# Final layernorm sums of the FFN phase: accumulation of y and y² moved from Pool and per-chunk ones-matmuls to Vector adds, with one cross-partition reduction at the end

A Trainium2 kernel in raw Bass, reviewed for correctness before it was run.

## The reference

~~~python
import numpy as np
import jax
import jax.numpy as jnp
def _softmax(x, axis=-1):
    return jax.nn.softmax(x, axis=axis)
def _gelu(x):
    return jax.nn.gelu(x, approximate=True)
def _silu(x):
    return jax.nn.silu(x)
def _sigmoid(x):
    return jax.nn.sigmoid(x)
def _layernorm(x, axis=-1, eps=1e-05):
    m = jnp.mean(x, axis=axis, keepdims=True)
    v = jnp.var(x, axis=axis, keepdims=True)
    return (x - m) / jnp.sqrt(v + eps)
def _scatter_add(tgt, idx, src, axis=0):
    return tgt.at[idx].add(src)
def _segment_sum(src, seg, n):
    return jax.ops.segment_sum(src, seg, n)
kernel_name = 'mk_decoder_postln_d1_seqx_r4_f1f54d'
def setup_inputs(seed: int=0):
    np.random.seed(seed)
    _w = jnp.asarray
    def _rec_inputs():
        import jax
        import jax.numpy as jnp
        _rk = jax.random.key(seed)
        x = -0.000125 + 0.9999 * jax.random.normal(jax.random.fold_in(_rk, 1), (2, 512, 1024), jnp.float32)
        _lenS = 512 - jax.random.randint(jax.random.fold_in(_rk, 7), (2,), 0, max(1, 512 // 4) + 1, jnp.int32)
        _lenS2 = 1024 - jax.random.randint(jax.random.fold_in(_rk, 8), (2,), 0, max(1, 1024 // 4) + 1, jnp.int32)
        _ctx_4096P = jax.random.normal(jax.random.fold_in(_rk, 11), (2, 16, 1024), jnp.float32)
        _ctx_4096c = jax.random.dirichlet(jax.random.fold_in(_rk, 511), 0.3 * jnp.ones((16,), jnp.float32), (2, 1024))
        _ctx_4096t = jnp.einsum('bsk,bkd->bsd', _ctx_4096c, _ctx_4096P)
        _ctx_4096t = _ctx_4096t * jax.lax.rsqrt(jnp.mean(jnp.square(_ctx_4096t)) + 1e-12) * 0.953939
        ctx_4096 = -5.72187e-05 + 0.999849 * (_ctx_4096t + 0.3 * jax.random.normal(jax.random.fold_in(_rk, 611), (2, 1024, 1024), jnp.float32))
        return (x, ctx_4096)
    x, ctx_4096 = _rec_inputs()
    def _L0_attn_setup():
        import jax, jax.numpy as jnp
        import numpy as np
        BATCH, SEQ, HIDDEN = (2, 1024, 1024)
        HEADS, HEAD_DIM, BLOCK = (32, 128, 64)
        LAYER_IDX, N_LAYERS = (1, 32)
        EPS = 1e-05
        def _decays():
            base = 1.0 / 2.0 ** (8.0 / HEADS)
            exponent = jnp.arange(HEADS, dtype=jnp.float32) + 1.0
            factor = 1.0 - LAYER_IDX / (N_LAYERS - 1 + 1e-05) + 1e-05
            slope = (base ** exponent * factor)[:, None, None]
            r = jnp.arange(BLOCK, dtype=jnp.float32) + 1.0
            q_decay = jnp.exp(-slope * r[:, None])
            k_decay = jnp.exp(-slope * (BLOCK - r)[:, None])
            diff = r[:, None] - r[None, :]
            diag = slope[None] * diff[None, None]
            diag = jnp.where(diag >= 0, -diag, -jnp.inf)
            diag_decay = jnp.exp(diag)
            block_decay = jnp.exp(-slope * BLOCK)
            return (q_decay, k_decay, diag_decay, block_decay)
        key = jax.random.key(seed)
        ks = jax.random.split(key, 5)
        s = 0.02
        return {'hidden_states': jax.random.normal(ks[0], (BATCH, SEQ, HIDDEN), jnp.float32), 'qkv_w': jax.random.normal(ks[1], (3 * HEADS * HEAD_DIM, HIDDEN), jnp.float32) * s, 'out_w': jax.random.normal(ks[2], (HIDDEN, HEADS * HEAD_DIM), jnp.float32) * s, 'gate_w': jax.random.normal(ks[3], (HEADS * HEAD_DIM, HIDDEN), jnp.float32) * s, 'norm_w': jnp.ones((HEADS * HEAD_DIM,), jnp.float32)}
    _L0_attn_all = _L0_attn_setup()
    _L0_attn_in = {k: v for k, v in _L0_attn_all.items() if k in ('qkv_w', 'out_w', 'gate_w', 'norm_w')}
    del _L0_attn_all
    def _L0_xattn_setup():
        import jax, jax.numpy as jnp
        import numpy as np
        QMIN = 0.0
        QMAX = 255.0
        def fake_quant(x, scale, zp):
            s = scale.reshape(())
            z = zp.reshape(())
            q = jnp.clip(jnp.round(x / s + z), QMIN, QMAX)
            return (q - z) * s
        key = jax.random.key(seed)
        k1, k2 = jax.random.split(key)
        B, M, K, N = (4, 512, 1024, 1024)
        x1 = jax.random.normal(k1, (B, M, K), dtype=jnp.float32)
        x2 = jax.random.normal(k2, (B, K, N), dtype=jnp.float32)
        x1_scale = jnp.full((1,), 8.0 / 255.0, dtype=jnp.float32)
        x1_zp = jnp.full((1,), 128.0, dtype=jnp.float32)
        x2_scale = jnp.full((1,), 8.0 / 255.0, dtype=jnp.float32)
        x2_zp = jnp.full((1,), 128.0, dtype=jnp.float32)
        return {'x1': x1, 'x2': x2, 'x1_scale': x1_scale, 'x1_zp': x1_zp, 'x2_scale': x2_scale, 'x2_zp': x2_zp}
    _L0_xattn_all = _L0_xattn_setup()
    _L0_xattn_in = {k: v for k, v in _L0_xattn_all.items() if k in ('x1_scale', 'x1_zp', 'x2_scale', 'x2_zp')}
    del _L0_xattn_all
    def _L0_ffn_setup():
        import jax, jax.numpy as jnp
        import numpy as np
        B, L, H, Dh, M = (4, 512, 16, 64, 256)
        D = H * Dh
        key = jax.random.key(seed)
        kx, ku, kd, kp = jax.random.split(key, 4)
        x = jax.random.normal(kx, (B, L, D), dtype=jnp.float32)
        up = jax.random.normal(ku, (H, Dh, M), dtype=jnp.float32)
        down = jax.random.normal(kd, (H, M, Dh), dtype=jnp.float32)
        perm = jax.random.permutation(kp, D)
        return {'x': x, 'up': up, 'down': down, 'perm': perm}
    _L0_ffn_all = _L0_ffn_setup()
    _L0_ffn_in = {k: v for k, v in _L0_ffn_all.items() if k in ('up', 'down', 'perm')}
    del _L0_ffn_all
    return {'x': x, 'ctx_4096': ctx_4096, 'L0_attn_qkv_w': _L0_attn_in['qkv_w'], 'L0_attn_out_w': _L0_attn_in['out_w'], 'L0_attn_gate_w': _L0_attn_in['gate_w'], 'L0_attn_norm_w': _L0_attn_in['norm_w'], 'L0_xattn_x1_scale': _L0_xattn_in['x1_scale'], 'L0_xattn_x1_zp': _L0_xattn_in['x1_zp'], 'L0_xattn_x2_scale': _L0_xattn_in['x2_scale'], 'L0_xattn_x2_zp': _L0_xattn_in['x2_zp'], 'L0_ffn_up': _L0_ffn_in['up'], 'L0_ffn_down': _L0_ffn_in['down'], 'L0_ffn_perm': _L0_ffn_in['perm']}
def reference(x, ctx_4096, L0_attn_qkv_w, L0_attn_out_w, L0_attn_gate_w, L0_attn_norm_w, L0_xattn_x1_scale, L0_xattn_x1_zp, L0_xattn_x2_scale, L0_xattn_x2_zp, L0_ffn_up, L0_ffn_down, L0_ffn_perm):
    import jax
    import jax.numpy as jnp
    def _L0_attn_ref(hidden_states, qkv_w, out_w, gate_w, norm_w):
        import jax, jax.numpy as jnp
        import numpy as np
        BATCH, SEQ, HIDDEN = (2, 1024, 1024)
        HEADS, HEAD_DIM, BLOCK = (32, 128, 64)
        LAYER_IDX, N_LAYERS = (1, 32)
        EPS = 1e-05
        def _decays():
            base = 1.0 / 2.0 ** (8.0 / HEADS)
            exponent = jnp.arange(HEADS, dtype=jnp.float32) + 1.0
            factor = 1.0 - LAYER_IDX / (N_LAYERS - 1 + 1e-05) + 1e-05
            slope = (base ** exponent * factor)[:, None, None]
            r = jnp.arange(BLOCK, dtype=jnp.float32) + 1.0
            q_decay = jnp.exp(-slope * r[:, None])
            k_decay = jnp.exp(-slope * (BLOCK - r)[:, None])
            diff = r[:, None] - r[None, :]
            diag = slope[None] * diff[None, None]
            diag = jnp.where(diag >= 0, -diag, -jnp.inf)
            diag_decay = jnp.exp(diag)
            block_decay = jnp.exp(-slope * BLOCK)
            return (q_decay, k_decay, diag_decay, block_decay)
        b, s, _ = hidden_states.shape
        h, d, bs = (HEADS, HEAD_DIM, BLOCK)
        nb = s // bs
        q_decay, k_decay, diag_decay, block_decay = _decays()
        qkv = jax.nn.silu(hidden_states @ qkv_w.T)
        qkv = qkv.reshape(b, s, h, 3, d)
        q = jnp.moveaxis(qkv[:, :, :, 0], 2, 1)
        k = jnp.moveaxis(qkv[:, :, :, 1], 2, 1)
        v = jnp.moveaxis(qkv[:, :, :, 2], 2, 1)
        def to_blocks(x):
            return jnp.moveaxis(x.reshape(b, h, nb, bs, d), 2, 0)
        qb, kb, vb = (to_blocks(q), to_blocks(k), to_blocks(v))
        def step(kv, blk):
            cq, ck, cv = blk
            scores = jnp.einsum('bhnd,bhmd->bhnm', cq, ck) * diag_decay
            intra = jnp.einsum('bhnm,bhmd->bhnd', scores, cv)
            inter = jnp.einsum('bhnd,bhde->bhne', cq * q_decay, kv)
            kv_next = kv * block_decay + jnp.einsum('bhnd,bhne->bhde', ck * k_decay, cv)
            return (kv_next, intra + inter)
        kv0 = jnp.zeros((b, h, d, d), hidden_states.dtype)
        _, out_blocks = jax.lax.scan(step, kv0, (qb, kb, vb))
        attn = jnp.moveaxis(out_blocks, 0, 2)
        attn = attn.reshape(b, h, s, d).transpose(0, 2, 1, 3).reshape(b, s, h * d)
        xf = attn.astype(jnp.float32)
        xf = xf * jax.lax.rsqrt(jnp.mean(xf * xf, axis=-1, keepdims=True) + EPS)
        normed = norm_w * xf.astype(attn.dtype)
        gate = jax.nn.sigmoid(hidden_states @ gate_w.T)
        return gate * normed @ out_w.T
    def _L0_xattn_ref(x1, x2, x1_scale, x1_zp, x2_scale, x2_zp):
        import jax, jax.numpy as jnp
        import numpy as np
        QMIN = 0.0
        QMAX = 255.0
        def fake_quant(x, scale, zp):
            s = scale.reshape(())
            z = zp.reshape(())
            q = jnp.clip(jnp.round(x / s + z), QMIN, QMAX)
            return (q - z) * s
        q1 = fake_quant(x1, x1_scale, x1_zp)
        q2 = fake_quant(x2, x2_scale, x2_zp)
        return jnp.matmul(q1, q2)
    def _L0_ffn_ref(x, up, down, perm):
        import jax, jax.numpy as jnp
        import numpy as np
        B, L, H, Dh, M = (4, 512, 16, 64, 256)
        D = H * Dh
        b, l, Dm = x.shape
        h, d = (up.shape[0], up.shape[1])
        unperm = jnp.argsort(perm)
        t = x.reshape(b * l, Dm)
        t = t[:, perm]
        t = t.reshape(b * l, h, d)
        t = jnp.einsum('bhd,hdm->bhm', t, up)
        t = jax.nn.gelu(t, approximate=False)
        t = jnp.einsum('bhm,hmd->bhd', t, down)
        t = t.reshape(b * l, h * d)
        t = t[:, unperm]
        out = t.reshape(b, l, Dm)
        return out
    x = _layernorm(x + _L0_attn_ref(x, L0_attn_qkv_w, L0_attn_out_w, L0_attn_gate_w, L0_attn_norm_w), axis=-1)
    x = _layernorm(x + _L0_xattn_ref(x, ctx_4096, L0_xattn_x1_scale, L0_xattn_x1_zp, L0_xattn_x2_scale, L0_xattn_x2_zp), axis=-1)
    x = _layernorm(x + _L0_ffn_ref(x, L0_ffn_up, L0_ffn_down, L0_ffn_perm), axis=-1)
    return x
_drawn_inputs = setup_inputs
def setup_inputs(seed=0):
    import zlib
    import numpy as np
    out = dict(_drawn_inputs(seed))
    spreads = {'L0_attn_norm_w': (1.0, 0.2)}
    factors = {}
    for name, (base, spread) in spreads.items():
        noise = np.random.default_rng([zlib.crc32(name.encode()), seed]).standard_normal(out[name].shape)
        drawn = base * np.exp(spread * noise) if base else spread * noise
        out[name] = jnp.asarray(drawn.astype(out[name].dtype))
    for name, factor in factors.items():
        out[name] = (out[name] * factor).astype(out[name].dtype)
    return out
~~~

## The kernel before

This version passed the check below.

Parts that the change does not touch are left out, as marked.

~~~python
import concourse.bass as bass
from concourse import mybir
from contextlib import ExitStack
F32 = mybir.dt.float32
F16 = mybir.dt.float16
BF16 = mybir.dt.bfloat16
I32 = mybir.dt.int32
ALU = mybir.AluOpType
ACT = mybir.ActivationFunctionType
P = 128
B, S, D = 2, 512, 1024
KT = D // P
ST = S // P
H, HD = 32, 128
GH = 2
NG = H // GH
HT = S // 2
CTX = 1024
FH, FD, FM = 16, 64, 256
FP = FH * FD // P
HALF = 512
W_SCALE = 64.0
G_SCALE = 1.0 / 16.0
EPS = 1e-5
Q_MAX = 255.0
Q_MID = 128.0
ROUND = 1.5 * 2.0 ** 23
LAYER_IDX, N_LAYERS = 1, 32
NSTAGE = 5
NH = 8
POOL_SUMS = (0, 2, 4)
QT = KT // 2
BLK = QT * P
PRODUCTS = {1: (0, 0, 0), 2: (1, 1, 0), 3: (6, 3, 1), 4: (3, 6, 2), 5: (2, 2, 1), 6: (4, 4, 1), 7: (5, 5, 2)}
UNITS = (0, 1, 2, 3)
LATE_BLOCKS = (5, 1)
CTX_BLOCKS = (0, 4, 2, 6)
SPARE_BLOCK = 3
AHEAD = 2
LAG = 3
BEHIND = 3
STAGGER = (1, 1)
SCORE_GROUPS = ((0,), (1, 3), (2,))
S_OFF = {0: 0, 1: S, 3: 2 * S - P, 2: 2 * S}
N_SCORES = sum(S - P * j for j in range(ST))
SEMAPHORES = (
    ["const_in", "ones_set", "quant_set", "x_hi", "x_lo", "w_hi", "w_lo", "sig", "silu", "qkv_hi", "qkv_lo",
     "gate_sig", "score_mm", "decayed", "s_hi", "s_lo", "attend_mm", "sq", "gated", "g_hi", "g_lo", "ssq", "out_mm",
     "acc", "ctx_scaled", "ctx_clamped", "row_mm", "row", "norm_mm", "norm_var", "norm_eps", "norm_rstd",
     "resid", "stats", "aggr", "var_eps", "rstd", "shift", "normed", "q1_scaled", "q1_clamped", "q1_n", "q1_tmm",
     "q1_t", "rsum_mm", "rsum", "rowed", "x_mm", "x_acc", "t_mm", "t_copy", "ffn_in", "up_mm", "gelu", "down_mm", "y", "sum_act", "sum1", "sq_pool", "sum2", "sq_last", "total_mm", "mean", "mean2", "var", "var_c",
     "inv", "rs", "y_sub", "y_pool", "y_mul", "stored", "bits_set", "x_t1", "x_t3", "x_t2", "x_t4", "pair_sum",
     "prod_mm", "seeded", "p7_copied", "u3", "c22", "v_mm", "v_copied", "v_sub"]
    + ["stashed", "stash_out"] + [f"ctx_in{b}" for b in range(B)] + [f"pair_in{i}" for i in range(2)] + [f"v_turned{r}" for r in range(GH * 2)] + [f"v_late{b}" for b in range(B)] + [f"xm_in{i}" for i in range(4)]
    + [f"raw_in{i}" for i in range(NSTAGE)] + [f"raw_out{i}" for i in range(NSTAGE)]
    + [f"decay_in{i}" for i in range(2)]
    + [f"gathered{b}_{p}" for b in range(B) for p in range(FP)]
)
HELD = ("held", 0)
class Ring:
    def __init__(self, slots, free_at):
        self.slots, self.free_at, self.at = list(slots), free_at, 0
    def take(self):
        assert any(self.free_at[slot] is not HELD for slot in self.slots)
        while self.free_at[self.slots[self.at]] is HELD:
# ... lines 66 to 73 left out
class Plan:
    def __init__(self):
# ... lines 76 to 92 left out
        self.g_done, self.g_free = {}, [None, None]
        self.ssq_done, self.acc_done = ("ones_set", 1), {}
        self.ctx_done, self.stash = [None, None], None
        self.row_done, self.row_free = [None, None], [None, None]
        self.q1n_free, self.q1t_free = {}, {}
        self.x2_stored, self.x2_over = [[], []], [None, None]
        self.h_free, self.h_at = [None] * NH, 0
        self.sum_free = [[None, None], [None, None]]
        self.sq_last_free = [None, None]
        self.sqf_free = None
        self.all_up = [False, False]
    def tick(self, name, by=1):
        self.value[name] = self.value.get(name, 0) + by
        return name, self.value[name]
    def add(self, kind, **fields):
        fields["kind"] = kind
        self.steps.append(fields)
        return fields
    def load(self, b, s):
        i, slot, free = self.raw.take()
        self.add("load", b=b, s=s, slot=slot, free=free)
        return i, self.tick(f"raw_in{slot}", 16)
# ... lines 115 to 207 left out
    def gate_out(self, r):
# ... lines 209 to 211 left out
        self.release(place, self.gate_done[r // 2])
    def silu(self, done, place, sign, dst, dst_free):
        gi = self.sig_at % 2
        self.sig_at += 1
# ... lines 216 to 394 left out
    def rows_phase(self, b):
        tiles, at = [self.rows_tile(b, s) for s in range(ST)], 0
        while tiles:
# ... lines 398 to 402 left out
                except StopIteration:
                    tiles.remove(tile)
                yield
            at += 1
            if self.row_done[b] is None and at > 3:
                self.context_row(b)
                yield
    def ffn_phase(self, b):
        got, hs, ys, t_y = {}, {}, {}, {}
        to_sum, to_total, totals, done = [], [], [], []
        for p in range(FP):
            self.add("gather", b=b, p=p, stored=list(self.x2_stored[b]), over=self.x2_over[b])
            got[p] = self.tick(f"gathered{b}_{p}", 16)
            yield
        def up_half(p, mc):
            two = [self.ring.take() for _ in range(2)]
            st = self.add("up", b=b, p=p, mc=mc, banks=[t[1] for t in two], free=[t[2] for t in two], x=got[p],
                          w=self.ffn_w, mm=[self.tick("up_mm") for _ in range(2)], slots=[], h_free=[])
            for a in range(2):
                slot = self.h_at % NH
                self.h_at += 1
                st["slots"].append(slot)
                st["h_free"].append(self.h_free[slot])
                gelu = self.tick("gelu")
# ... lines 427 to 429 left out
        def down_half(p, mc):
# ... lines 431 to 434 left out
            for a in range(2):
                slot, gelu = hs.pop((p, a, mc))
                st["slots"].append(slot)
                st["h"].append(gelu)
                st["mm"] = self.tick("down_mm")
                self.h_free[slot] = [st["mm"]]
            if mc == 1:
                y = self.tick("y")
                self.ring.give(i, y)
                to_sum.append((p, y))
        def add_sums():
            if not to_sum:
                return
            p, y = to_sum.pop(0)
            free = self.sum_free[b]
            if p == POOL_SUMS[0]:
                self.add("sums_first", b=b, p=p, y=y, free1=free[0], free2=free[1])
                free[:] = self.tick("sum1"), self.tick("sum_act")
            elif p in POOL_SUMS:
                self.add("sums", b=b, p=p, y=y, sq_free=self.sqf_free, sq=self.tick("sq_pool"), free1=free[0], free2=free[1])
                free[:] = self.tick("sum1"), self.tick("sum2")
                self.sqf_free = free[1]
            else:
                i = p % 2 if p < FP - 1 else 0
                self.add("square", b=b, p=p, i=i, y=y, free=self.sq_last_free[i])
                to_total.append((i, p, y, self.tick("sq_last")))
        def total():
            if not to_total:
                return
            i, p, y, sq = to_total.pop(0)
            first, last = not totals, p == FP - 1
            if first:
                totals.extend(self.ring.take() for _ in range(2))
            self.add("total", b=b, p=p, i=i, y=y, sq=sq, first=first, last=last, banks=[t[1] for t in totals],
                     free=[t[2] for t in totals] if first else [None, None], sums=list(self.sum_free[b]))
            done[:] = self.tick("total_mm"), self.tick("total_mm")
            self.sq_last_free[i] = done[1]
        for n in range(2 * FP + LAG):
            if n < 2 * FP:
                up_half(n // 2, n % 2)
                yield
            self.all_up[b] = n >= 2 * FP
            add_sums()
            if n >= LAG:
                down_half((n - LAG) // 2, (n - LAG) % 2)
                total()
                yield
        add_sums()
        total()
        st = self.add("last_stats", b=b, banks=[t[1] for t in totals], sum1=done[0], sum2=done[1],
                      mean=self.tick("mean"), mean2=self.tick("mean2"), var=self.tick("var"), var_c=self.tick("var_c"),
                      inv=self.tick("inv"))
        rs = self.tick("rs")
        self.ring.give(totals[0][0], st["mean"])
        self.ring.give(totals[1][0], st["inv"])
        yield
        for p in range(FP + BEHIND):
            if p < FP:
                self.add("last_shift", b=b, p=p, mean=st["mean"])
                t_y[p] = self.tick("y_pool" if b == 0 else "y_sub")
            if p >= BEHIND:
# ... lines 496 to 669 left out
def final_part(plan):
# ... lines 671 to 736 left out
    plan.q1n_free.update({(1, i): max(plan.gate_free) for i in range(GH)})
    some(rows[0], 2)
    for j in range(8, 16):
        some(rows[0], 1)
        out(n, j)
        if j % 2:
            some(rows[1], (j - 8) // 2)
    plan.sum_free[0] = list(plan.sig_free)
    plan.sq_last_free[:] = plan.decay_free
    plan.sqf_free = plan.s7_free
    run((rows[0], 2), (rows[1], 1), until=lambda done: rows[0] in done)
    plan.ring = Ring(range(8), plan.bank_free)
    plan.h_free[:] = [[max(plan.v_hl_free), ("rowed", plan.value["rowed"])]] * 4 + [[plan.g_free[0]]] * 2 + [[plan.g_free[1]]] * 2
    ffn = [plan.ffn_phase(b) for b in range(B)]
    some(rows[1], 1)
    for _ in range(FP):
        next(ffn[0])
        next(rows[1])
    run((rows[1], 2), (ffn[0], 1), until=lambda done: rows[1] in done)
    plan.sum_free[1] = [plan.q1n_free[(0, 0)], plan.q1n_free[(0, 1)]]
    some(ffn[0], 3)
    some(ffn[1], FP)
    run((ffn[0], 1), until=lambda done: plan.all_up[0])
    run((ffn[0], 1), (ffn[1], 1), until=lambda done: ffn[0] in done)
# ... lines 761 to 766 left out
class Chip:
    def __init__(self, nc, stack, dram):
        def sb(name, shape, dt):
            return stack.enter_context(nc.sbuf_tensor(name, shape, dt))
        self.dram = dram
        self.sem = {n: stack.enter_context(nc.semaphore(n)) for n in SEMAPHORES}
# ... lines 773 to 797 left out
        self.small = sb("small", [P, B * ST, 8], F32)
        self.x2p = [a[:, :, :].rearrange("p t d -> p (t d)").rearrange("p (k s) -> p k s", k=KT) for a in self.acc]
        block = [self.xb[:, i].rearrange("p n k s -> p (n k s)") for i in range(7)]
        half = [[self.xb[:, i, :, :, b * HT:(b + 1) * HT].rearrange("p n k s -> p (n k) s") for i in range(7)]
                for b in range(B)]
        self.ctx_block = [[half[b][i].bitcast(BF16) for i in CTX_BLOCKS] for b in range(B)]
        self.ctx_q = [[self.ctx_block[b][k // 2][:, k % 2 * 4:k % 2 * 4 + 4] for k in range(KT)] for b in range(B)]
        ffn = self.wp[:, :, :, :, :].rearrange("p w n c m -> p (w n c m)").bitcast(F32)
        self.up_sb, self.down_sb = (ffn[:, i * 2 * D:(i + 1) * 2 * D] for i in range(2))
        self.vo_late = [half[0][i] for i in LATE_BLOCKS]
        raw_flat = self.raw_pair[:, :, :, :].rearrange("p w c m -> p (w c m)")
        self.raw = [raw_flat[:, i * D:(i + 1) * D] for i in range(4)]
        self.raw.append(self.sums_pair[:, 0:2].rearrange("p c m -> p (c m)"))
        self.sq32 = self.s7
        q_flat = self.units["q"][:, :, :, :, :].rearrange("p h n b s -> p (h n b s)")
        k_flat = self.units["k"][:, :, :, :, :].rearrange("p h n b s -> p (h n b s)")
        self.t1_32 = q_flat.bitcast(F32)
        self.t2_32 = k_flat.bitcast(F32)
        self.q1_t = [[half[0][SPARE_BLOCK][:, :, i * P:(i + 1) * P].bitcast(BF16) for i in range(2)],
                     [k_flat[:, i * D:(i + 1) * D].bitcast(BF16).rearrange("p (k s) -> p k s", k=KT) for i in range(2)]]
        self.q1_n = [[self.gates[:, i, b].bitcast(BF16) for i in range(2)] for b in range(B)]
        self.sums = ([t[:, :] for t in self.sig32], [self.gates[:, i, 0] for i in range(2)])
        v_flat = self.v_hl[:, :, :, :, :, :, :].rearrange("p h n b i g d -> p (h n b i g d)")
        self.ctx_row = [self.v_hl[:, :, :, 0].rearrange("p h n i g d -> p (h n) (i g d)").bitcast(F32),
# ... lines 822 to 827 left out
        self.banks = [stack.enter_context(nc.psum_tensor(f"bank{i}", [P, HALF], F32)) for i in range(8)]
# ... lines 829 to 873 left out
    def split_targets(self, st):
# ... lines 875 to 880 left out
        return [(slice(0, S), self.split_target(dst))]
    def split_target(self, dst):
        if dst[0] == "v":
            return [self.v_hl[:, dst[2], n, dst[1]].rearrange("p i g d -> p (i g d)") for n in range(2)]
# ... lines 885 to 892 left out
    def stats_of(self, st):
        return self.stats[:, st["b"] * ST + st["s"]]
def like(ap, dst):
    return ap if len(dst.shape) == 2 else ap.rearrange("p (b s) -> p b s", b=B)
def until(engine, sem, token):
    if token is not None:
        engine.wait_ge(sem[token[0]], token[1])
def sync_program(sp, c, plan):
    sem = c.sem
    for st in plan.steps:
# ... lines 903 to 906 left out
        elif kind == "ffn_load":
            until(sp, sem, st["free"])
            sp.dma_start({"up": c.up_sb, "down": c.down_sb}[st["name"]], c.dram[st["name"]]).then_inc(sem["ffn_in"], 16)
        elif kind == "decay":
            slot = st["h"] % 2
            until(sp, sem, st["free"])
            sp.dma_start(c.decay_sb[slot][:, :], c.dram["decay"][st["h"]]).then_inc(sem[f"decay_in{slot}"], 16)
        elif kind == "pair_load":
            slot = st["slot"]
# ... lines 916 to 918 left out
        elif kind == "v_turn":
# ... lines 920 to 922 left out
            sp.dma_start(c.v_hl[:, r % 2, :, :, :, 1 - r // 2].rearrange("p n b i d -> p (n b i) d"),
                         c.v_units[r], transpose=True).then_inc(sem[f"v_turned{r}"], 16)
        elif kind == "v_turn_late":
            b, r = st["b"], st["r"]
# ... lines 927 to 929 left out
            for n in range(2):
                sp.dma_start(c.v_hl[:, r % 2, n, b, :, 1 - r // 2], units[:, n * HT:(n + 1) * HT],
                             transpose=True).then_inc(sem[f"v_late{b}"], 16)
        elif kind == "stash_round":
            sp.wait_ge(sem["stashed"], st["done"][1])
# ... lines 935 to 955 left out
def tensor_program(pe, c, plan):
    sem = c.sem
    for st in plan.steps:
        kind = st["kind"]
        b = st.get("b")
        if kind == "dummy":
            pe.wait_ge(sem["ones_set"], 1)
            pe.matmul(c.banks[1][:, :], c.ones16[:, :], c.ssq[:, 0, :].bitcast(BF16)[:, 0:S], start=True,
                      stop=True).then_inc(sem["bits_set"])
        elif kind == "product":
            i, halves = st["i"], b is not None
# ... lines 967 to 1042 left out
        elif kind == "row_scale":
# ... lines 1044 to 1046 left out
            pe.matmul(c.banks[st["bank"]][:, 0:1], c.ssq[:, b, cols], c.ones32[:, 0:1], start=True,
                      stop=True).then_inc(sem["norm_mm"])
        elif kind == "q1_transpose":
            ps, src = c.banks[st["bank"]][:, :].bitcast(BF16), c.q1_n[b][st["s"] % 2]
# ... lines 1051 to 1056 left out
        elif kind == "row_sum":
            bank, qt = c.banks[st["bank"]], c.q1_t[b][st["s"] % 2]
            until(pe, sem, st["free"])
            pe.wait_ge(sem["q1_t"], st["q1t"][1])
            pe.wait_ge(sem[f"ctx_in{b}"], st["ctx"][1])
            for k in range(KT):
                mm = pe.matmul(bank[:, 0:1], qt[:, k, :], c.ones16[:, 0:1], start=k == 0, stop=k == KT - 1)
            mm.then_inc(sem["rsum_mm"])
        elif kind == "ctx_product":
            qt = c.q1_t[b][st["s"] % 2]
            for half, part in enumerate(st["parts"]):
                bank = c.banks[part["bank"]]
                until(pe, sem, part["free"])
                for k in range(KT):
                    mm = pe.matmul(bank[:, :], qt[:, k, :], c.ctx_q[b][k][:, 2 * half:2 * half + 2], start=k == 0, stop=k == KT - 1)
                mm.then_inc(sem["x_mm"])
        elif kind == "x2_store":
            x = c.acc[b][:, st["s"], :]
            pe.wait_ge(sem["normed"], st["x2"][1])
            for half, part in enumerate(st["parts"]):
                bank = c.banks[part["bank"]]
                until(pe, sem, part["free"])
                for k in range(4):
                    cols = slice((half * 4 + k) * P, (half * 4 + k + 1) * P)
                    mm = pe.transpose(bank[:, k * P:(k + 1) * P], x[:, cols], c.ident32[:, :])
                mm.then_inc(sem["t_mm"])
        elif kind == "up":
            pe.wait_ge(sem[st["x"][0]], st["x"][1])
            pe.wait_ge(sem["ffn_in"], st["w"][1])
            for a in range(2):
                rows, at = slice(a * FD, (a + 1) * FD), st["p"] * FM + st["mc"] * P
                until(pe, sem, st["free"][a])
                pe.matmul(c.banks[st["banks"][a]][:, :], c.up_sb[rows, at:at + P], c.x2p[b][rows, st["p"], :], start=True,
                          stop=True).then_inc(sem["up_mm"])
        elif kind == "down":
            p, mc, bank = st["p"], st["mc"], c.banks[st["bank"]]
            until(pe, sem, st["free"])
            for a in range(2):
                at = ((2 * p + a) * 2 + mc) * FD
                pe.wait_ge(sem["gelu"], st["h"][a][1])
                pe.matmul(bank[a * FD:(a + 1) * FD, :], c.down_sb[:, at:at + FD], c.hid[st["slots"][a]], start=mc == 0,
                          stop=mc == 1).then_inc(sem["down_mm"])
        elif kind == "total":
            y, sq, first = c.x2p[b][:, st["p"], :], c.decay_sb[st["i"]][:, :], st["first"]
            tot1, tot2 = (c.banks[i][:, :] for i in st["banks"])
            until(pe, sem, st["free"][0])
            until(pe, sem, st["free"][1])
            if st["last"]:
                until(pe, sem, st["sums"][0])
                pe.matmul(tot1, c.ones32[:, :], c.sums[b][0], start=first, stop=False)
                until(pe, sem, st["sums"][1])
                pe.matmul(tot2, c.ones32[:, :], c.sums[b][1], start=first, stop=False)
            pe.wait_ge(sem["y"], st["y"][1])
            pe.matmul(tot1, c.ones32[:, :], y, start=first and not st["last"], stop=st["last"]).then_inc(sem["total_mm"])
            pe.wait_ge(sem["sq_last"], st["sq"][1])
            pe.matmul(tot2, c.ones32[:, :], sq, start=first and not st["last"], stop=st["last"]).then_inc(sem["total_mm"])
def scalar_program(act, c, plan):
    sem, d = c.sem, c.dram
    for dst, src in ((c.nw_sb, "norm_w"), (c.ident32, "ident"), (c.perm_sb, "perm"),
                     (c.quant_sb, "quant")):
        act.dma_start(dst[:, :], d[src]).then_inc(sem["const_in"], 16)
    for st in plan.steps:
        kind = st["kind"]
        b = st.get("b")
        if kind == "pair_split":
# ... lines 1122 to 1141 left out
        elif kind == "copy_p7":
            act.wait_ge(sem["prod_mm"], st["mm"][1])
            until(act, sem, st["free"])
            act.activation(c.s7[:, :], c.banks[2][:, :], ACT.Copy).then_inc(sem["p7_copied"])
        elif kind == "gate_out":
            r = st["r"]
# ... lines 1148 to 1174 left out
        elif kind == "attend":
            bank = c.banks[st["bank"]]
            act.wait_ge(sem["attend_mm"], st["mm"][1])
            until(act, sem, st["sq_free"])
            act.activation(c.sig32[st["gi"]][:, :], bank[:, :], ACT.Square).then_inc(sem["sq"])
            act.wait_ge(sem["gated"], st["gated"][1])
            until(act, sem, st["g_free"])
# ... lines 1182 to 1197 left out
        elif kind == "q1_transpose":
            act.wait_ge(sem["q1_tmm"], st["mm"][1])
            until(act, sem, st["dst_free"])
            act.activation(c.q1_t[b][st["s"] % 2], c.banks[st["bank"]][:, :].bitcast(BF16).rearrange("p (k s) -> p k s", k=KT),
                           ACT.Copy).then_inc(sem["q1_t"])
        elif kind == "x2_store":
            raw = c.raw[st["slot"]]
            for half, part in enumerate(st["parts"]):
                act.wait_ge(sem["t_mm"], part["mm"][1])
                until(act, sem, st["free"])
                act.activation(raw[:, half * HALF:(half + 1) * HALF], c.banks[part["bank"]][:, :],
                               ACT.Copy).then_inc(sem["t_copy"])
            act.wait_ge(sem["t_copy"], part["copy"][1])
            cols = slice(st["s"] * P, (st["s"] + 1) * P)
            act.dma_start(d["scratch"][b].rearrange("(k p) s -> p k s", p=P)[:, :, cols],
                          raw[:, :].rearrange("p (k s) -> p k s", k=KT)).then_inc(sem[f"raw_out{st['slot']}"], 16)
        elif kind == "up":
            for a in range(2):
                act.wait_ge(sem["up_mm"], st["mm"][a][1])
                for token in st["h_free"][a]:
                    until(act, sem, token)
                act.activation(c.hid[st["slots"][a]], c.banks[st["banks"][a]][:, :], ACT.Gelu).then_inc(sem["gelu"])
        elif kind == "sums_first":
            act.wait_ge(sem["y"], st["y"][1])
            until(act, sem, st["free2"])
            act.activation(c.sums[b][1], c.x2p[b][:, st["p"], :], ACT.Square).then_inc(sem["sum_act"])
        elif kind == "square":
            act.wait_ge(sem["y"], st["y"][1])
            until(act, sem, st["free"])
            act.activation(c.decay_sb[st["i"]][:, :], c.x2p[b][:, st["p"], :], ACT.Square).then_inc(sem["sq_last"])
        elif kind == "last_stats":
            mean, rstd = c.sums[b][0], c.sums[b][1]
            act.wait_ge(sem["total_mm"], st["sum1"][1])
            act.activation(mean, c.banks[st["banks"][0]][:, :], ACT.Copy, scale=1.0 / D).then_inc(sem["mean"])
            act.wait_ge(sem["mean"], st["mean"][1])
            act.activation(rstd, mean, ACT.Square).then_inc(sem["mean2"])
            act.wait_ge(sem["inv"], st["inv"][1])
            act.activation(rstd, rstd, ACT.Sqrt).then_inc(sem["rs"])
def vector_program(dve, c, plan):
    sem = c.sem
    dve.memset(c.ones32[:, :], 1.0)
    dve.memset(c.ones16[:, :], 1.0)
    dve.memset(c.neg_half[:, :], -0.5)
# ... lines 1241 to 1243 left out
    for st in plan.steps:
# ... lines 1245 to 1259 left out
        elif kind == "x_t3":
            t3 = c.x2p[1][:, 0:QT, :]
            dve.wait_ge(sem["xm_in2"], 16)
            dve.wait_ge(sem["x_t1"], 1)
            dve.tensor_tensor(t3, c.x2p[1][:, QT:KT, :], t3, ALU.subtract).then_inc(sem["x_t3"])
        elif kind == "x_t2":
            dve.wait_ge(sem["x_t1"], 1)
            dve.wait_ge(sem["xm_in2"], 16)
            dve.tensor_tensor(c.t2_32.rearrange("p (k s) -> p k s", k=QT), c.t1_32.rearrange("p (k s) -> p k s", k=QT),
                              c.x2p[1][:, QT:KT, :], ALU.add).then_inc(sem["x_t2"])
        elif kind == "x_t4":
            t4 = c.x2p[0][:, QT:KT, :]
# ... lines 1272 to 1280 left out
        elif kind == "u3":
            bank = c.banks[2]
            dve.wait_ge(sem["prod_mm"], st["mm"][1])
            dve.wait_ge(sem["p7_copied"], st["p7"][1])
            dve.tensor_tensor(bank[:, :], c.banks[1][:, :], c.s7[:, :], ALU.add).then_inc(sem["u3"])
        elif kind == "c22":
            dve.wait_ge(sem["prod_mm"], st["mm"][1])
            dve.tensor_tensor(c.s7[:, :], c.banks[1][:, :], c.s7[:, :], ALU.add).then_inc(sem["c22"])
        elif kind == "v_sub":
            bank = c.banks[st["bank"]]
# ... lines 1291 to 1293 left out
        elif kind == "silu":
            src = c.placed(st["place"])
            dve.wait_ge(sem["sig"], st["sig"][1])
            dve.scalar_tensor_tensor(out=src, in0=src, scalar=st["sign"] / W_SCALE, in1=c.sig32[st["gi"]][:, :],
                                     op0=ALU.mult, op1=ALU.mult).then_inc(sem["silu"])
            dve.wait_ge(sem["qkv_hi"], st["hi"][1])
            for cols, (hi, lo) in c.split_targets(st):
                ins = split_low(like(src[:, cols], lo), 1.0, hi, lo)
            ins.then_inc(sem["qkv_lo"])
        elif kind == "out":
            bank, dst = c.banks[st["bank"]], c.acc[b][:, st["s"], st["half"] * HALF:(st["half"] + 1) * HALF]
            dve.wait_ge(sem["out_mm"], st["mm"][1])
            if st["n"] == 0:
                dve.tensor_copy(dst, bank[:, :]).then_inc(sem["acc"])
            else:
                dve.wait_ge(sem["acc"], st["before"][1])
                dve.tensor_tensor(dst, dst, bank[:, :], ALU.add).then_inc(sem["acc"])
        elif kind == "stash_round":
            src, dst = c.stash_of(st["slot"])
            dve.wait_ge(sem["ctx_scaled"], st["scaled"][1])
            dve.tensor_scalar(src, src, Q_MAX, ROUND, ALU.min, ALU.add).then_inc(sem["ctx_clamped"])
            dve.wait_ge(sem["ctx_clamped"], st["clamped"][1])
            dve.tensor_scalar(dst, src, -(ROUND + Q_MID), None, ALU.add).then_inc(sem["stashed"])
        elif kind == "quant_consts":
            dve.wait_ge(sem["const_in"], 64)
# ... lines 1319 to 1322 left out
            dve.tensor_scalar(c.c2, c.z2, -1.0, Q_MID, ALU.mult, ALU.add)
            dve.tensor_tensor(c.s12, c.s1, c.s2, ALU.mult).then_inc(sem["norm_eps"])
            dve.wait_ge(sem["norm_eps"], 1)
            dve.tensor_tensor(c.c1s, c.c1, c.s12, ALU.mult)
            dve.tensor_tensor(c.c2s, c.c2, c.s12, ALU.mult).then_inc(sem["norm_eps"])
            dve.wait_ge(sem["norm_eps"], 2)
            dve.tensor_tensor(c.kc, c.c1s, c.c2, ALU.mult).then_inc(sem["norm_eps"])
            dve.wait_ge(sem["norm_eps"], 3)
            dve.tensor_scalar(c.kc, c.kc, float(CTX), None, ALU.mult).then_inc(sem["quant_set"])
            dve.wait_ge(sem["quant_set"], 1)
        elif kind == "scores":
# ... lines 1334 to 1351 left out
        elif kind == "attend":
            h, bank = st["h"], c.banks[st["bank"]]
            dve.wait_ge(sem["sq"], st["sq"][1])
            dve.wait_ge(sem["gate_sig"], st["gate"][1])
            if h == 0 and b == 0:
                dve.wait_ge(sem["const_in"], 64)
            dve.scalar_tensor_tensor(out=bank[:, :], in0=bank[:, :], scalar=c.nw_sb[:, h:h + 1],
                                     in1=c.gate_at(st), op0=ALU.mult, op1=ALU.mult).then_inc(sem["gated"])
            hi, lo = (c.g_hl[b][:, h % GH, i] for i in range(2))
            dve.wait_ge(sem["g_hi"], st["hi"][1])
            split_low(bank[:, :], G_SCALE, hi, lo).then_inc(sem["g_lo"])
        elif kind == "context_row":
            for half, part in enumerate(st["parts"]):
                dve.wait_ge(sem["row_mm"], part["mm"][1])
                until(dve, sem, st["row_free"])
                dve.tensor_scalar(c.ctx_row[b][:, 2 * half:2 * half + 2],
                                  c.banks[part["bank"]][:, :].rearrange("p (c s) -> p c s", c=2), c.c1s, c.kc,
                                  ALU.mult, ALU.add).then_inc(sem["row"])
        elif kind == "row_scale":
            power = (G_SCALE * W_SCALE) ** 2
            dve.wait_ge(sem["norm_mm"], st["mm"][1])
            dve.tensor_scalar(c.small_of(st)[:, 4:5], c.banks[st["bank"]][:, 0:1], power / (H * HD), power * EPS,
                              ALU.mult, ALU.add).then_inc(sem["norm_var"])
        elif kind == "residual":
            x = c.acc[b][:, st["s"], :]
# ... lines 1377 to 1379 left out
            dve.scalar_tensor_tensor(out=x, in0=x, scalar=c.small_of(st)[:, 5:6], in1=c.raw[st["slot"]][:, :],
                                     op0=ALU.mult, op1=ALU.add).then_inc(sem["resid"])
        elif kind == "stats":
            x, sm, stats = c.acc[b][:, st["s"], :], c.small_of(st), c.stats_of(st)
# ... lines 1384 to 1388 left out
        elif kind == "normalise":
            sm = c.small_of(st)
            dve.wait_ge(sem["rstd"], st["rstd"][1])
            dve.tensor_scalar(sm[:, 7:8], sm[:, 0:1], sm[:, 3:4], -1.0, ALU.mult, ALU.mult).then_inc(sem["shift"])
        elif kind == "quantise":
            src = c.raw[st["slot"]][:, :]
# ... lines 1395 to 1400 left out
        elif kind == "row_sum":
            x, sm = c.acc[b][:, st["s"], :].rearrange("p (c s) -> p c s", c=4), c.small_of(st)
            dve.wait_ge(sem["rsum_mm"], st["mm"][1])
            dve.tensor_scalar(sm[:, 6:7], c.banks[st["bank"]][:, 0:1], c.c2s, None, ALU.mult).then_inc(sem["rsum"])
            dve.wait_ge(sem["rsum"], st["rsum"][1])
            dve.wait_ge(sem["row"], st["row"][1])
            dve.scalar_tensor_tensor(out=x, in0=x, scalar=sm[:, 6:7], in1=c.ctx_row[b], op0=ALU.add,
                                     op1=ALU.add).then_inc(sem["rowed"])
        elif kind == "ctx_product":
            for half, part in enumerate(st["parts"]):
                x = c.acc[b][:, st["s"], half * HALF:(half + 1) * HALF]
                dve.wait_ge(sem["x_mm"], part["mm"][1])
                dve.wait_ge(sem["rowed"], st["rowed"][1])
                dve.scalar_tensor_tensor(out=x, in0=c.banks[part["bank"]][:, :], scalar=c.s12, in1=x, op0=ALU.mult,
                                         op1=ALU.add).then_inc(sem["x_acc"])
        elif kind == "down":
            if st["mc"] == 1:
                y = c.x2p[b][:, st["p"], :]
                dve.wait_ge(sem["down_mm"], st["mm"][1])
                dve.tensor_tensor(y, c.banks[st["bank"]][:, :], y, ALU.add).then_inc(sem["y"])
        elif kind == "last_stats":
            var, rstd = c.banks[st["banks"][1]][:, :], c.sums[b][1]
            dve.wait_ge(sem["mean2"], st["mean2"][1])
            dve.wait_ge(sem["total_mm"], st["sum2"][1])
            dve.scalar_tensor_tensor(out=var, in0=var, scalar=1.0 / D, in1=rstd, op0=ALU.mult,
                                     op1=ALU.subtract).then_inc(sem["var"])
            dve.wait_ge(sem["var"], st["var"][1])
            dve.tensor_scalar(var, var, 0.0, EPS, ALU.max, ALU.add).then_inc(sem["var_c"])
            dve.wait_ge(sem["var_c"], st["var_c"][1])
            dve.reciprocal(rstd, var).then_inc(sem["inv"])
        elif kind == "last_shift":
            if b == 1:
                y = c.x2p[b][:, st["p"], :]
                dve.wait_ge(sem["mean"], st["mean"][1])
                dve.tensor_tensor(y, y, c.sums[b][0], ALU.subtract).then_inc(sem["y_sub"])
        elif kind == "last_scale":
            y = c.x2p[b][:, st["p"], :]
            dve.wait_ge(sem[st["y"][0]], st["y"][1])
            dve.wait_ge(sem["rs"], st["rs"][1])
            dve.tensor_tensor(y, y, c.sums[b][1], ALU.mult).then_inc(sem["y_mul"])
def gpsimd_program(pool, c, plan):
    sem, d = c.sem, c.dram
    for st in plan.steps:
# ... lines 1444 to 1456 left out
        elif kind == "attend":
            pool.wait_ge(sem["sq"], st["sq"][1])
            pool.wait_ge(sem[st["ssq_before"][0]], st["ssq_before"][1])
            pool.tensor_tensor(c.ssq[:, b], c.ssq[:, b], c.sig32[st["gi"]][:, :], ALU.add).then_inc(sem["ssq"])
        elif kind == "row_scale":
            sm = c.small_of(st)
            pool.wait_ge(sem["norm_var"], st["var"][1])
            pool.tensor_tensor(sm[:, 5:6], sm[:, 4:5], c.neg_half[:, 0:1], ALU.pow).then_inc(sem["norm_rstd"])
        elif kind == "stats":
# ... lines 1466 to 1470 left out
        elif kind == "gather":
            p = st["p"]
            for token in st["stored"]:
                pool.wait_ge(sem[token[0]], token[1])
            pool.wait_ge(sem["const_in"], 64)
            pool.wait_ge(sem["t_mm"], st["over"][1])
            pool.indirect_dma_start(c.x2p[b][:, p, :], None, d["scratch"][b],
                                    bass.IndirectOffsetOnAxis(ap=c.perm_sb[:, p:p + 1], axis=0)
                                    ).then_inc(sem[f"gathered{b}_{p}"], 16)
        elif kind == "sums_first":
            pool.wait_ge(sem["y"], st["y"][1])
            until(pool, sem, st["free1"])
            pool.tensor_copy(c.sums[b][0], c.x2p[b][:, st["p"], :]).then_inc(sem["sum1"])
        elif kind == "sums":
            y, (sum1, sum2) = c.x2p[b][:, st["p"], :], c.sums[b]
            pool.wait_ge(sem["y"], st["y"][1])
            until(pool, sem, st["sq_free"])
            pool.tensor_tensor(c.sq32[:, :], y, y, ALU.mult).then_inc(sem["sq_pool"])
            until(pool, sem, st["free1"])
            pool.tensor_tensor(sum1, sum1, y, ALU.add).then_inc(sem["sum1"])
            pool.wait_ge(sem["sq_pool"], st["sq"][1])
            until(pool, sem, st["free2"])
            pool.tensor_tensor(sum2, sum2, c.sq32[:, :], ALU.add).then_inc(sem["sum2"])
        elif kind == "last_shift":
            if b == 0:
                y = c.x2p[b][:, st["p"], :]
                pool.wait_ge(sem["mean"], st["mean"][1])
                pool.tensor_tensor(y, y, c.sums[b][0], ALU.subtract).then_inc(sem["y_pool"])
        elif kind == "last_scale":
            p = st["p"]
            pool.wait_ge(sem["y_mul"], st["mul"][1])
            pool.indirect_dma_start(d["out"][b], bass.IndirectOffsetOnAxis(ap=c.perm_sb[:, p:p + 1], axis=0),
                                    c.x2p[b][:, p, :], None).then_inc(sem["stored"], 16)
    pool.wait_ge(sem["stored"], 16 * B * FP)
def decoder_program(nc, dram):
    plan = make_plan()
# ... lines 1507 to 1513 left out
def kernel(x, ctx_4096, L0_attn_qkv_w, L0_attn_out_w, L0_attn_gate_w, L0_attn_norm_w, L0_xattn_x1_scale,
# ... lines 1515 to 1545 left out
    dram = {n: nc.dram_tensor(n, a.shape, mybir.dt.from_np(a.dtype), kind="ExternalInput").ap() for n, a in data.items()}
    dram["out"] = [nc.dram_tensor(f"out_t{b}", (D, S), F32, kind="ExternalOutput").ap() for b in range(B)]
    dram["ctx16"] = [nc.dram_tensor(f"ctx16_{b}", (P, KT * D), BF16, kind="Internal").ap() for b in range(B)]
    dram["scratch"] = [nc.dram_tensor(f"x2_t{b}", (D, S), F32, kind="Internal").ap() for b in range(B)]
# ... lines 1550 to 1553 left out
~~~

## The change

The last layernorm needs the sum of y and of y² over all 1024 channels, held as eight chunks of 128 partitions. The change has ScalarE square every chunk and VectorE add chunks into `sums[b]`, so TensorE does only one ones-matmul per sum at the end. For the second batch the last chunk still goes through TensorE directly, which shortens the tail. Pool no longer takes part in the sums, and the PSUM banks for the totals are taken only when they are needed.

~~~diff
--- before.py
+++ after.py
@@ -27,9 +27,8 @@
 ROUND = 1.5 * 2.0 ** 23
 LAYER_IDX, N_LAYERS = 1, 32
 NSTAGE = 5
 NH = 8
-POOL_SUMS = (0, 2, 4)
 QT = KT // 2
 BLK = QT * P
 PRODUCTS = {1: (0, 0, 0), 2: (1, 1, 0), 3: (6, 3, 1), 4: (3, 6, 2), 5: (2, 2, 1), 6: (4, 4, 1), 7: (5, 5, 2)}
 UNITS = (0, 1, 2, 3)
@@ -47,9 +46,9 @@
     ["const_in", "ones_set", "quant_set", "x_hi", "x_lo", "w_hi", "w_lo", "sig", "silu", "qkv_hi", "qkv_lo",
      "gate_sig", "score_mm", "decayed", "s_hi", "s_lo", "attend_mm", "sq", "gated", "g_hi", "g_lo", "ssq", "out_mm",
      "acc", "ctx_scaled", "ctx_clamped", "row_mm", "row", "norm_mm", "norm_var", "norm_eps", "norm_rstd",
      "resid", "stats", "aggr", "var_eps", "rstd", "shift", "normed", "q1_scaled", "q1_clamped", "q1_n", "q1_tmm",
-     "q1_t", "rsum_mm", "rsum", "rowed", "x_mm", "x_acc", "t_mm", "t_copy", "ffn_in", "up_mm", "gelu", "down_mm", "y", "sum_act", "sum1", "sq_pool", "sum2", "sq_last", "total_mm", "mean", "mean2", "var", "var_c",
+     "q1_t", "rsum_mm", "rsum", "rowed", "x_mm", "x_acc", "t_mm", "t_copy", "ffn_in", "up_mm", "gelu", "down_mm", "y", "sum_act", "sum1", "sum2", "sq_last", "total_mm", "mean", "mean2", "var", "var_c",
      "inv", "rs", "y_sub", "y_pool", "y_mul", "stored", "bits_set", "x_t1", "x_t3", "x_t2", "x_t4", "pair_sum",
      "prod_mm", "seeded", "p7_copied", "u3", "c22", "v_mm", "v_copied", "v_sub"]
     + ["stashed", "stash_out"] + [f"ctx_in{b}" for b in range(B)] + [f"pair_in{i}" for i in range(2)] + [f"v_turned{r}" for r in range(GH * 2)] + [f"v_late{b}" for b in range(B)] + [f"xm_in{i}" for i in range(4)]
     + [f"raw_in{i}" for i in range(NSTAGE)] + [f"raw_out{i}" for i in range(NSTAGE)]
@@ -98,9 +97,8 @@
         self.x2_stored, self.x2_over = [[], []], [None, None]
         self.h_free, self.h_at = [None] * NH, 0
         self.sum_free = [[None, None], [None, None]]
         self.sq_last_free = [None, None]
-        self.sqf_free = None
         self.all_up = [False, False]
     def tick(self, name, by=1):
         self.value[name] = self.value.get(name, 0) + by
         return name, self.value[name]
@@ -408,9 +406,9 @@
                 self.context_row(b)
                 yield
     def ffn_phase(self, b):
         got, hs, ys, t_y = {}, {}, {}, {}
-        to_sum, to_total, totals, done = [], [], [], []
+        to_sum, to_add, begun, totals, done = [], [], [], [], []
         for p in range(FP):
             self.add("gather", b=b, p=p, stored=list(self.x2_stored[b]), over=self.x2_over[b])
             got[p] = self.tick(f"gathered{b}_{p}", 16)
             yield
@@ -441,45 +439,42 @@
             if mc == 1:
                 y = self.tick("y")
                 self.ring.give(i, y)
                 to_sum.append((p, y))
+        def square():
+            if to_sum:
+                p, y = to_sum.pop(0)
+                i = p % 2
+                self.add("square", b=b, p=p, i=i, y=y, free=self.sum_free[b][1] if p == 0 else self.sq_last_free[i])
+                to_add.append((p, i, y, self.tick("sum_act" if p == 0 else "sq_last")))
         def add_sums():
-            if not to_sum:
-                return
-            p, y = to_sum.pop(0)
-            free = self.sum_free[b]
-            if p == POOL_SUMS[0]:
-                self.add("sums_first", b=b, p=p, y=y, free1=free[0], free2=free[1])
-                free[:] = self.tick("sum1"), self.tick("sum_act")
-            elif p in POOL_SUMS:
-                self.add("sums", b=b, p=p, y=y, sq_free=self.sqf_free, sq=self.tick("sq_pool"), free1=free[0], free2=free[1])
-                free[:] = self.tick("sum1"), self.tick("sum2")
-                self.sqf_free = free[1]
-            else:
-                i = p % 2 if p < FP - 1 else 0
-                self.add("square", b=b, p=p, i=i, y=y, free=self.sq_last_free[i])
-                to_total.append((i, p, y, self.tick("sq_last")))
+            if to_add and to_add[0][0] < FP - b:
+                p, i, y, sq = to_add.pop(0)
+                if p == 0:
+                    begun.append(sq)
+                else:
+                    self.add("sums", b=b, p=p, i=i, y=y, free=self.sum_free[b][0], sq=sq,
+                             before=begun[0] if p == 1 else self.sum_free[b][1])
+                    self.sum_free[b] = [self.tick("sum1"), self.tick("sum2")]
+                    self.sq_last_free[i] = self.sum_free[b][1]
         def total():
-            if not to_total:
-                return
-            i, p, y, sq = to_total.pop(0)
-            first, last = not totals, p == FP - 1
-            if first:
-                totals.extend(self.ring.take() for _ in range(2))
-            self.add("total", b=b, p=p, i=i, y=y, sq=sq, first=first, last=last, banks=[t[1] for t in totals],
-                     free=[t[2] for t in totals] if first else [None, None], sums=list(self.sum_free[b]))
+            totals.extend(self.ring.take() for _ in range(2))
+            st = self.add("total", b=b, banks=[t[1] for t in totals], free=[t[2] for t in totals], sums=list(self.sum_free[b]),
+                          last=to_add.pop(0) if to_add else None)
             done[:] = self.tick("total_mm"), self.tick("total_mm")
-            self.sq_last_free[i] = done[1]
+            if st["last"]:
+                self.sq_last_free[st["last"][1]] = done[1]
         for n in range(2 * FP + LAG):
             if n < 2 * FP:
                 up_half(n // 2, n % 2)
                 yield
             self.all_up[b] = n >= 2 * FP
-            add_sums()
+            square()
             if n >= LAG:
                 down_half((n - LAG) // 2, (n - LAG) % 2)
-                total()
+                add_sums()
                 yield
+        square()
         add_sums()
         total()
         st = self.add("last_stats", b=b, banks=[t[1] for t in totals], sum1=done[0], sum2=done[1],
                       mean=self.tick("mean"), mean2=self.tick("mean2"), var=self.tick("var"), var_c=self.tick("var_c"),
@@ -742,9 +737,8 @@
         if j % 2:
             some(rows[1], (j - 8) // 2)
     plan.sum_free[0] = list(plan.sig_free)
     plan.sq_last_free[:] = plan.decay_free
-    plan.sqf_free = plan.s7_free
     run((rows[0], 2), (rows[1], 1), until=lambda done: rows[0] in done)
     plan.ring = Ring(range(8), plan.bank_free)
     plan.h_free[:] = [[max(plan.v_hl_free), ("rowed", plan.value["rowed"])]] * 4 + [[plan.g_free[0]]] * 2 + [[plan.g_free[1]]] * 2
     ffn = [plan.ffn_phase(b) for b in range(B)]
@@ -807,9 +801,8 @@
         self.vo_late = [half[0][i] for i in LATE_BLOCKS]
         raw_flat = self.raw_pair[:, :, :, :].rearrange("p w c m -> p (w c m)")
         self.raw = [raw_flat[:, i * D:(i + 1) * D] for i in range(4)]
         self.raw.append(self.sums_pair[:, 0:2].rearrange("p c m -> p (c m)"))
-        self.sq32 = self.s7
         q_flat = self.units["q"][:, :, :, :, :].rearrange("p h n b s -> p (h n b s)")
         k_flat = self.units["k"][:, :, :, :, :].rearrange("p h n b s -> p (h n b s)")
         self.t1_32 = q_flat.bitcast(F32)
         self.t2_32 = k_flat.bitcast(F32)
@@ -1096,21 +1089,24 @@
                 pe.wait_ge(sem["gelu"], st["h"][a][1])
                 pe.matmul(bank[a * FD:(a + 1) * FD, :], c.down_sb[:, at:at + FD], c.hid[st["slots"][a]], start=mc == 0,
                           stop=mc == 1).then_inc(sem["down_mm"])
         elif kind == "total":
-            y, sq, first = c.x2p[b][:, st["p"], :], c.decay_sb[st["i"]][:, :], st["first"]
             tot1, tot2 = (c.banks[i][:, :] for i in st["banks"])
+            last = st["last"]
             until(pe, sem, st["free"][0])
+            until(pe, sem, st["sums"][0])
+            pe.matmul(tot1, c.ones32[:, :], c.sums[b][0], start=True, stop=not last)
             until(pe, sem, st["free"][1])
-            if st["last"]:
-                until(pe, sem, st["sums"][0])
-                pe.matmul(tot1, c.ones32[:, :], c.sums[b][0], start=first, stop=False)
-                until(pe, sem, st["sums"][1])
-                pe.matmul(tot2, c.ones32[:, :], c.sums[b][1], start=first, stop=False)
-            pe.wait_ge(sem["y"], st["y"][1])
-            pe.matmul(tot1, c.ones32[:, :], y, start=first and not st["last"], stop=st["last"]).then_inc(sem["total_mm"])
-            pe.wait_ge(sem["sq_last"], st["sq"][1])
-            pe.matmul(tot2, c.ones32[:, :], sq, start=first and not st["last"], stop=st["last"]).then_inc(sem["total_mm"])
+            until(pe, sem, st["sums"][1])
+            mm = pe.matmul(tot2, c.ones32[:, :], c.sums[b][1], start=True, stop=not last)
+            if last:
+                p, i, y, sq = last
+                pe.wait_ge(sem["y"], y[1])
+                pe.matmul(tot1, c.ones32[:, :], c.x2p[b][:, p, :], start=False, stop=True).then_inc(sem["total_mm"])
+                pe.wait_ge(sem["sq_last"], sq[1])
+                pe.matmul(tot2, c.ones32[:, :], c.decay_sb[i][:, :], start=False, stop=True).then_inc(sem["total_mm"])
+            else:
+                mm.then_inc(sem["total_mm"], 2)
 def scalar_program(act, c, plan):
     sem, d = c.sem, c.dram
     for dst, src in ((c.nw_sb, "norm_w"), (c.ident32, "ident"), (c.perm_sb, "perm"),
                      (c.quant_sb, "quant")):
@@ -1216,16 +1212,13 @@
                 act.wait_ge(sem["up_mm"], st["mm"][a][1])
                 for token in st["h_free"][a]:
                     until(act, sem, token)
                 act.activation(c.hid[st["slots"][a]], c.banks[st["banks"][a]][:, :], ACT.Gelu).then_inc(sem["gelu"])
-        elif kind == "sums_first":
-            act.wait_ge(sem["y"], st["y"][1])
-            until(act, sem, st["free2"])
-            act.activation(c.sums[b][1], c.x2p[b][:, st["p"], :], ACT.Square).then_inc(sem["sum_act"])
         elif kind == "square":
+            dst = c.sums[b][1] if st["p"] == 0 else c.decay_sb[st["i"]][:, :]
             act.wait_ge(sem["y"], st["y"][1])
             until(act, sem, st["free"])
-            act.activation(c.decay_sb[st["i"]][:, :], c.x2p[b][:, st["p"], :], ACT.Square).then_inc(sem["sq_last"])
+            act.activation(dst, c.x2p[b][:, st["p"], :], ACT.Square).then_inc(sem["sum_act" if st["p"] == 0 else "sq_last"])
         elif kind == "last_stats":
             mean, rstd = c.sums[b][0], c.sums[b][1]
             act.wait_ge(sem["total_mm"], st["sum1"][1])
             act.activation(mean, c.banks[st["banks"][0]][:, :], ACT.Copy, scale=1.0 / D).then_inc(sem["mean"])
@@ -1417,8 +1410,17 @@
             if st["mc"] == 1:
                 y = c.x2p[b][:, st["p"], :]
                 dve.wait_ge(sem["down_mm"], st["mm"][1])
                 dve.tensor_tensor(y, c.banks[st["bank"]][:, :], y, ALU.add).then_inc(sem["y"])
+        elif kind == "sums":
+            p, (sum1, sum2) = st["p"], c.sums[b]
+            y = c.x2p[b]
+            dve.wait_ge(sem["y"], st["y"][1])
+            until(dve, sem, st["free"])
+            dve.tensor_tensor(sum1, y[:, 0, :] if p == 1 else sum1, y[:, p, :], ALU.add).then_inc(sem["sum1"])
+            dve.wait_ge(sem["sq_last"], st["sq"][1])
+            until(dve, sem, st["before"])
+            dve.tensor_tensor(sum2, sum2, c.decay_sb[st["i"]][:, :], ALU.add).then_inc(sem["sum2"])
         elif kind == "last_stats":
             var, rstd = c.banks[st["banks"][1]][:, :], c.sums[b][1]
             dve.wait_ge(sem["mean2"], st["mean2"][1])
             dve.wait_ge(sem["total_mm"], st["sum2"][1])
@@ -1476,22 +1478,8 @@
             pool.wait_ge(sem["t_mm"], st["over"][1])
             pool.indirect_dma_start(c.x2p[b][:, p, :], None, d["scratch"][b],
                                     bass.IndirectOffsetOnAxis(ap=c.perm_sb[:, p:p + 1], axis=0)
                                     ).then_inc(sem[f"gathered{b}_{p}"], 16)
-        elif kind == "sums_first":
-            pool.wait_ge(sem["y"], st["y"][1])
-            until(pool, sem, st["free1"])
-            pool.tensor_copy(c.sums[b][0], c.x2p[b][:, st["p"], :]).then_inc(sem["sum1"])
-        elif kind == "sums":
-            y, (sum1, sum2) = c.x2p[b][:, st["p"], :], c.sums[b]
-            pool.wait_ge(sem["y"], st["y"][1])
-            until(pool, sem, st["sq_free"])
-            pool.tensor_tensor(c.sq32[:, :], y, y, ALU.mult).then_inc(sem["sq_pool"])
-            until(pool, sem, st["free1"])
-            pool.tensor_tensor(sum1, sum1, y, ALU.add).then_inc(sem["sum1"])
-            pool.wait_ge(sem["sq_pool"], st["sq"][1])
-            until(pool, sem, st["free2"])
-            pool.tensor_tensor(sum2, sum2, c.sq32[:, :], ALU.add).then_inc(sem["sum2"])
         elif kind == "last_shift":
             if b == 0:
                 y = c.x2p[b][:, st["p"], :]
                 pool.wait_ge(sem["mean"], st["mean"][1])
~~~

## The check

The check is the build for the chip, then a run in the instruction-level simulator with its race detector on. The run must end, and the outputs must be finite and agree with the reference within bounds. The ways it can end:

A. it passes
B. a data race: two accesses to the same memory (SBUF, PSUM or DRAM) that nothing orders, a PSUM bank conflict among them
C. a semaphore race: a wait that different increments can meet, or an increment or clear that is not ordered with a wait and can change what the wait sees
D. deadlock or hang: instructions wait on each other for ever, whether the build finds the cycle, the simulator stops, or the run times out
E. NaN or inf turns up in an output or on the way
F. wrong values: finite, but they differ from the reference by more than the check allows
G. a read of memory that was never written or still holds another tile's data, or an access out of bounds
H. the build refuses the kernel: no space, an operand or instruction that the hardware rules do not allow, or a check of the builder such as low-precision accumulation
I. the chip stops the program with an error

## The review, before the run

**Schedule.** FP = 8 and LAG = 3, so chunk p gets its `y` at n = 2p + 4. `square()` takes it at n = 2p + 5, or after the loop for p = 7. `add_sums()` follows in the same iteration with no `yield` between. The other batch therefore cannot plan a square into the same `decay_sb[i]` before `sq_last_free[i]` is updated.

For b = 0, "sums" runs for p = 1..7. For b = 1 it runs for p = 1..6, because `to_add[0][0] < FP - b` stops p = 7, and `total()` pops that entry. Every chunk is counted exactly once.

**sums[b][0].** VectorE starts it at p = 1 with `y[:, 0, :] if p == 1 else sum1`, so nothing unwritten is read. The first write waits for `sum_free[b][0]`, the `sig_free` or `q1n_free` token that guarded Pool's write before. Later adds wait for the previous `sum1`. The wait on `y` for p = 1 also covers y of chunk 0.

**sums[b][1].** ScalarE writes the p = 0 square after `sum_free[b][1]` and increments `sum_act`. VectorE waits for that through `begun[0]` at p = 1, then for its own previous `sum2`.

**decay_sb.** Slot p % 2 starts from `decay_free`. VectorE reads after `sq_last`, and the next square waits for that read's `sum2`. For b = 1, p = 7, slot 1 is read by TensorE after `pe.wait_ge(sem["sq_last"], sq[1])`.

**Semaphores.** `sum1`, `sum2` and `y` come only from VectorE, `sq_last` and `sum_act` only from ScalarE, and `total_mm` only from TensorE. Ticks are taken in plan order and each engine walks the same plan. Every new wait names an earlier step, so no cycle exists.

**total_mm.** For b = 0 two ticks are planned, and one `mm.then_inc(sem["total_mm"], 2)` moves 0 to 2. ScalarE waits for 1 and VectorE for 2. For b = 1 two single increments give 3 and 4. The first batch always finishes first.

**Overwrite of sums by the statistics.** ScalarE writes the mean into `sums[b][0]`, then its square into `sums[b][1]` after waiting only for `mean`. TensorE must have read both by then.
- For b = 0 the sole increment sits on the second matmul, so the wait for 1 covers both reads.
- For b = 1 both sums matmuls precede the incrementing y matmul. The old code relied on the same in-order completion.

**Lost ordering through Pool.** Pool no longer waits on `y` before the second batch's gathers. Those gathers still wait for the `stored` tokens and for `t_mm`, and the transposes behind `t_mm` waited for `normed`. Pool's `last_shift` on b = 0 follows `mean`, which follows `total_mm`, both sums, and through them every VectorE and ScalarE read of y.

**PSUM.** `total()` takes two banks and waits for each bank's free token. It opens each with `start=True` and closes with `stop` on the last matmul. Banks are given back on `mean` and `inv` as before. Holding them for less time cannot exhaust the ring of eight.

**Shapes and numerics.** All operands are fp32 from partition 0, and all but the stationary `c.ones32` are [128, 512]. VectorE reads only SBUF in the new adds. The sums are the same up to fp32 order. The visible uses of `sq32`, `sqf_free` and `sq_pool` are all removed.

**Least trusted place.** The increment by 2 on a matmul. The Trainium skill's overview page says compute semaphores increment by 1. If the builder enforces that, the build refuses the kernel. Nothing shown has such a check, and `then_inc` takes a count. A wait for 1 is met by a jump to 2.

Chances: A 87%, B 4%, C 2%, D 2%, E 0.5%, F 1%, G 0.5%, H 2.5%, I 0.5%.

Forecast: A

## The result

The version passed the check. It also gave the right result on a Trainium2 chip.

## Which parts matter

Each of these was run through the same check:

- the change without its part at lines 31 to 51 (from `POOL_SUMS = (0, 2, 4)`) of the kernel before: passed the check

## Why

The version passed, and the lines shown account for it at the places below, except that some first tokens, such as `sig_free` and `decay_free`, are set in lines left out.

**Reads of `sums[b]` against the statistics.** ScalarE overwrites both buffers. It writes the mean into `sums[b][0]` after waiting on `st["sum1"]`, then squares it into `sums[b][1]` after waiting only on `mean`. TensorE must have read both by then.
- For b = 0, `last` is None. The only increment is `mm.then_inc(sem["total_mm"], 2)`, and `mm` is the second matmul. The count goes from 0 to 2, so ScalarE's wait for 1 passes only once both reads are done. Had each matmul carried its own increment, the wait for 1 would have passed after the first. ScalarE's `Square` could then write `sums[0][1]` while the second matmul read it, which is a data race (not run).
- For b = 1, both sums matmuls come before the y matmul that carries the first increment. The Trainium skill's TensorE page says matmuls start and end in program order, so the wait on that increment covers both.

**Every chunk counted once.** The y of chunk p is planned at n = 2p + 4. Its square is planned at n = 2p + 5, or after the loop for p = 7. Batch 0 adds chunks 1 to 7 onto chunk 0. Batch 1 adds 1 to 6, since `to_add[0][0] < FP - b` is 7 < 7 for p = 7, and `total()` pops that entry as `last`. A bound of `FP` for both batches would move the last chunk into the adds and leave `last` None, with the right sum still. Dropping the pop would lose a chunk and give wrong values (not run).

**First use of the accumulators.** `y[:, 0, :] if p == 1 else sum1` means VectorE never reads `sums[b][0]` before writing it. The write waits for the buffer's former user through `free`. For `sums[b][1]`, ScalarE's square of chunk 0 waits for `sum_free[b][1]`, and the first add waits for that square through `begun[0]`. Later adds wait for the previous `sum2`.

**`decay_sb` shared by both batches.** `square()` and `add_sums()` run with no `yield` between them, so `sq_last_free[i]` names the latest reader before the other batch can plan a square into that slot. In a plan where the two batches' squares interleave, a `yield` there could let the other batch take a stale token and overwrite the slot before the add (not run).

**Overwriting y.** On b = 0 Pool's `last_shift` waits for `mean`. That follows `total_mm`, which follows all the adds, and ScalarE issues the mean after all of that batch's squares.

**PSUM.** Each total is opened by `start=True` and closed by one `stop`, since `stop=not last` is True for None and False for the tuple.

**The part left out.** The run without the part at lines 31 to 51 kept `POOL_SUMS` and the `sq_pool` semaphore, and passed. Those deletions are therefore cleanup, not something the pass depends on.

**Not settled.** No run removed a single wait, so which waits are strictly needed is not shown. The pass shows that an increment of 2 on a matmul is accepted here, not what increments are allowed in general. Speed is not shown.

## On a chip

The version also gave the right result on a Trainium2 chip, as the result states; it leaves open timings and inputs that this run did not meet. One hazard of that kind is a Vector add that reads what the previous Vector instruction wrote: the Trainium skill's Vector engine page reports stale reads on silicon without a semaphore, and here the first add waits for `y`, and each later add to an accumulator also waits for the previous `sum1` or `sum2`.

## The review in hindsight

The forecast was right. The step that decided it was the overwrite of `sums` by the statistics: "the sole increment sits on the second matmul, so the wait for 1 covers both reads", together with the separate count for b = 1. The check that no `yield` lies between `square()` and `add_sums()` closed the sharing of `decay_sb` between the batches.

Two supporting claims were stated briefly, and both hold. "Holding them for less time cannot exhaust the ring of eight" needs no count: the two banks are taken later than before and given back at the same place, so at no step of the plan are more banks held than in the version that passed. "The first batch always finishes first" was stated without its line. It does not matter to the outcome, because `tick` hands out values in plan order and TensorE walks the same plan.

The place named as least trusted, the increment by 2, turned out to be accepted by the build, the simulator and the chip run.

## What to carry to other kernels

When several reads are followed by one wait, check that the increment is carried by an instruction that cannot complete before any of those reads, which on one engine rests on that engine completing in order; then check which buffer the waiter overwrites next. When an accumulation moves to another engine, follow each accumulator through its first write, its middle adds and its last reader, and count each chunk once for every branch. For a scratch slot shared by two interleaved plans, check that the token naming its last reader is stored before the other plan can run.
